# A change to a kernel

A Trainium2 kernel in raw Bass. Each change is traced through the code before it is run; then its result is given, and at the end why.

## The inputs

From the reference program:

~~~python
kernel_name = 'mk_xattn_ffn_d2_seqx_r4_6bf1f6'
~~~

The reference program's inputs, by name, type and shape:

~~~text
x: float32 [16, 128, 512]
ctx_2048: float32 [16, 128, 512]
L0_xattn_Wi: float32 [1536, 16]
L0_xattn_bi: float32 [16]
L0_xattn_Wf: float32 [1536, 16]
L0_xattn_bf: float32 [16]
L0_xattn_ln_scale: float32 [512]
L0_ffn_rms_weight: float32 [512]
L0_ffn_router_w: float32 [512, 8]
L0_ffn_w_gate: float32 [8, 512, 256]
L0_ffn_w_up: float32 [8, 512, 256]
L0_ffn_w_down: float32 [8, 256, 512]
L0_ffn_sw_gate: float32 [512, 256]
L0_ffn_sw_up: float32 [512, 256]
L0_ffn_sw_down: float32 [256, 512]
L1_xattn_q_w: float32 [512, 2048]
L1_xattn_q_b: float32 [2048]
L1_xattn_k_w: float32 [512, 2048]
L1_xattn_k_b: float32 [2048]
L1_xattn_v_w: float32 [512, 2048]
L1_xattn_v_b: float32 [2048]
L1_xattn_ki_w: float32 [512, 2048]
L1_xattn_ki_b: float32 [2048]
L1_xattn_vi_w: float32 [512, 2048]
L1_xattn_vi_b: float32 [2048]
L1_xattn_o_w: float32 [2048, 512]
L1_xattn_o_b: float32 [512]
L1_xattn_nq_s: float32 [2048]
L1_xattn_nkt_s: float32 [2048]
L1_xattn_nki_s: float32 [2048]
L1_ffn_weight: float32 [512, 512]
L1_ffn_bias: float32 [512]
~~~

## The kernel

This version passes the check below. Parts that the changes do not touch are left out, as marked.

~~~python
from contextlib import ExitStack
import numpy as np
import concourse.bass as bass
from concourse import mybir
F32 = mybir.dt.float32
F32R = mybir.dt.float32r
BF16 = mybir.dt.bfloat16
U32 = mybir.dt.uint32
ALU = mybir.AluOpType
ACT = mybir.ActivationFunctionType
AX = mybir.AxisListType.X
P = 128
B, S, D = 16, 128, 512
T = B * S
# ... lines 15 to 17 left out
N = GB * S
H0, DH0 = 16, 32
E, F = 8, 256
FC = F // P
TILES = 2 * T // P + E - 1
# ... lines 23 to 28 left out
        self.eng, self.sem, self.base, self.done, self.i, self.per = eng, sem, 0, 0, 0, 0
# ... lines 30 to 38 left out
class Phase:
# ... lines 40 to 49 left out
    def sb(self, name, shape, dt=F32):
        return self.stack.enter_context(self.nc.sbuf_tensor(f"{self.name}_{name}", shape, dt))
    def sem(self, name):
        self.sems.append(self.nc.alloc_semaphore(name=f"{self.name}_{name}"))
        return self.sems[-1]
    def hold(self, eng, sem):
        eng.sem_inc(sem, 1)
# ... lines 57 to 60 left out
def three_passes(nc, out, lead_l, trail_l, lead_r, trail_r, first, last):
    nc.tensor.matmul(out, lead_l, lead_r, start=first, stop=False)
    nc.tensor.matmul(out, lead_l, trail_r, start=False, stop=False)
    return nc.tensor.matmul(out, trail_l, lead_r, start=False, stop=last)
# ... lines 65 to 101 left out
def gates(nc, K, M, ctx_dram, Wi, bi, Wf, bf):
    with Phase(nc, "gates") as ph:
        sb, sem = ph.sb, ph.sem
# ... lines 105 to 109 left out
        keep = sb("keep", [32, GB, S])
# ... lines 111 to 127 left out
        held_act = sem("held_act")
        block = ph.block()
        ps = K.ps
# ... lines 131 to 156 left out
        def _(act):
# ... lines 158 to 163 left out
            def body(g, first):
                for c in range(C):
                    act.wait_ge(turned, FIRST + g * (2 * C) + c + 1)
                    ph.hold(act, held_act)
                    nc.scalar.activation(M.ctxT[:, c, bass.ds(g * N, N)], ps[:, c, :], ACT.Copy).then_inc(cT_done, 1)
# ... lines 169 to 181 left out
            nc.scalar.activation(M.g[0:32, :], grow[:], ACT.Copy).then_inc(g_lead, 1)
            for kind in range(2):
                act.wait_ge(nat_T, kind + 1)
                nc.scalar.activation(M.nat[:, kind].rearrange("p g b h -> p (g b) h"),
                                     ps[:, kind, :].rearrange("p (n h) -> p n h", h=32)[:, :, 0:H0],
                                     ACT.Copy).then_inc(nat_done, 1)
# ... lines 188 to 190 left out
        def _(dve):
# ... lines 192 to 203 left out
            def decays(g):
                cols = bass.ds(g * N, N)
                dve.wait_ge(sp_done, g + 1)
                nc.vector.tensor_tensor(logf[:], f_min[32:64, :], f_abs[32:64, :], ALU.subtract).then_inc(logf_done, 1)
# ... lines 208 to 234 left out
            nc.vector.tensor_tensor(M.g[32:64, :], grow[:], M.g[0:32, :].bitcast(F32), ALU.subtract).then_inc(g_trail, 1)
# ... lines 236 to 268 left out
def heads(nc, K, M, ctx_dram, ln_scale, blank_dram):
# ... lines 270 to 272 left out
    with Phase(nc, "heads") as ph:
        sb, sem = ph.sb, ph.sem
# ... lines 275 to 298 left out
        held_act, held_pool, held_pe, held_sp, held_dve = (
            sem("held_act"), sem("held_pool"), sem("held_pe"), sem("held_sp"), sem("held_dve"))
# ... lines 301 to 310 left out
        ps = K.ps
# ... lines 312 to 378 left out
        def _(act):
            act.wait_ge(masks, 1)
            act.wait_ge(qz_blank, 1)
            nc.scalar.activation(pick[:], ident2[:], ACT.Copy).then_inc(pick_done, 1)
            def keys(g, c):
                nc.scalar.activation(kT[:, c, :], M.ctxT[:, c, bass.ds(g * N, N)], ACT.Copy).then_inc(kT_done, 1)
            def query(g, h):
                c, j = divmod(h, 4)
                r = slice(32 * j, 32 * j + 32)
                nc.scalar.activation(qz[r, c % 2, j, :], M.xnT[r, c, bass.ds(g * N, N)], ACT.Copy).then_inc(qz_done, 1)
# ... lines 389 to 397 left out
            def pair(g, k):
                act.wait_ge(pv, g * PER + 2 * k + 2)
                if k == 0 and not (isinstance(g, int) and g == 0):
                    act.wait_ge(norm_done, FIRST + g - 1)
                ph.hold(act, held_act)
                nc.scalar.activation(hraw[:, bass.ds(half(g), 1), :, 2 * k:2 * k + 2, :].rearrange("p a b j e -> p (a b) j e"),
                                     ps[:, 2 + k % 2, 0:GB * 2 * (DH0 + 1)].rearrange("p (b j e) -> p b j e", b=GB, j=2),
                                     ACT.Copy).then_inc(h_done, 1)
# ... lines 406 to 409 left out
            def square(g):
                act.wait_ge(centred, g + 1)
                act.wait_ge(res_done, FIRST + g)
                ph.hold(act, held_act)
# ... lines 414 to 417 left out
            def body(g, first):
                for n in range(PER):
                    exp(g, n + 2, first)
                    if n % 2 == 0:
                        if n:
                            pair(g, n // 2 - 1)
                        elif not first:
                            pair(g - 1, PAIRS - 1)
                    if n % 4 == 2:
                        act.wait_ge(qk, g * PAIRS + (n // 4) * 2 + 2)
                        ph.hold(act, held_act)
                        keys(after(g, PER)[0], n // 4)
                    if n or not first:
                        act.wait_ge(qk, g * PAIRS + (n - 1) // 4 * 2 + 2)
                        ph.hold(act, held_act)
# ... lines 433 to 447 left out
            with act.Fori(1, G) as g:
                body(g, False)
            pair(G - 1, PAIRS - 1)
# ... lines 451 to 455 left out
        def _(dve):
            own = Own(dve, own_dve)
            def argument(g, n):
                g1, h = after(g, n)
                dve.wait_ge(gb, g * PER + n + 1)
                nc.vector.tensor_tensor(arg[:, n % 2], M.nat[:, 0, bass.ds(g1, 1), :, h:h + 1].rearrange("p a b h -> p (a b) h")
                                        .broadcast_to([P, GB, S]),
                                        ps[:, n % 2, :].rearrange("p (b s) -> p b s", b=GB),
                                        ALU.subtract).then_inc(arg_done, 1)
# ... lines 465 to 504 left out
            with dve.Fori(1, G) as g:
# ... lines 506 to 537 left out
        def _(pe):
# ... lines 539 to 583 left out
            with pe.Fori(1, G) as g:
# ... lines 585 to 594 left out
def turn(nc, K, ph, block, stage, lead, trail, ctx_dram=None, rms=None, logits=None, router=None, normal=None):
    sb, sem = ph.sb, ph.sem
# ... lines 597 to 603 left out
    loaded_w, own_dve, held, held_act = sem("turn_loaded_w"), sem("turn_own_dve"), sem("turn_held"), sem("turn_held_act")
# ... lines 605 to 610 left out
    ps = K.ps
    @block.sync
    def _(sp):
        if rms is not None:
            sp.dma_start(wcol[:], rms.rearrange("(c p) -> p c", p=P), allow_slow_non_contiguous=True).then_inc(loaded_w, 16)
            sp.dma_start(rw[:], router.rearrange("(c p) e -> p c e", p=P)).then_inc(loaded_w, 16)
            with sp.Fori(0, G // 2) as i:
# ... lines 618 to 631 left out
    def _(dve):
# ... lines 633 to 635 left out
        own = Own(dve, own_dve)
# ... lines 637 to 644 left out
        def stage_rows(i, q):
# ... lines 646 to 649 left out
            for b in range(GB):
                g4 = (i * 2 + q) * GB + b
                ins = nc.vector.tensor_scalar(
                    stage[:, q, b, :], K.x[:, bass.ds(g4, 1), :].rearrange("p a d -> p (a d)"),
                    mv[:, bass.ds(g4, 1), 0:1].rearrange("p a d -> p (a d)"), scale[:, bass.ds(g4, 1)],
                    ALU.subtract, ALU.mult)
            ins.then_inc(staged, 1)
        def body(i, more):
            for q in range(2):
                cols = bass.ds((i * 2 + q) * N, N)
                for c in range(C):
                    dve.wait_ge(lead_done, i * (2 * C) + q * C + c + 1)
                    src = ps[:, c + 4 * q, :] if rms is None else plain[:, q, c, :]
                    nc.vector.tensor_tensor(trail[:, c, cols], src, lead[:, c, cols].bitcast(F32),
                                            ALU.subtract).then_inc(trail_done, 1)
# ... lines 665 to 669 left out
        with dve.Fori(0, G // 2 - 1) as i:
# ... lines 671 to 673 left out
    def _(act):
# ... lines 675 to 679 left out
        with act.Fori(0, G // 2) as i:
            for q in range(2):
                cols = bass.ds((i * 2 + q) * N, N)
                for c in range(C):
                    act.wait_ge(turned, i * (2 * C) + q * C + c + 1)
                    if rms is None:
                        ph.hold(act, held_act)
                        nc.scalar.activation(lead[:, c, cols], ps[:, c + 4 * q, :], ACT.Copy).then_inc(lead_done, 1)
                    else:
# ... lines 689 to 693 left out
                        ph.hold(act, held_act)
                        nc.scalar.activation(lead[:, c, cols], plain[:, q, c, :], ACT.Copy).then_inc(lead_done, 1)
            if rms is not None:
                for q in range(2):
                    act.wait_ge(logit_mm, 2 + i * 2 + q + 1)
                    ph.hold(act, held_act)
# ... lines 700 to 703 left out
    def _(pe):
        pe.sem_inc(logit_mm, 2)
        with pe.Fori(0, G // 2) as i:
# ... lines 707 to 733 left out
def choose(nc, K, R, ph, block, bank, logits):
    sb, sem = ph.sb, ph.sem
# ... lines 736 to 741 left out
    number = sb("number", [P, B, E])
    tile_number = sb("tile_number", [P, TILES + 1, E])
    tile_size = sb("tile_size", [P, E, B])
    before = sb("before", [P, P])
    keep = sb("keep", [P, E, B])
# ... lines 747 to 755 left out
    passed = sb("passed", [P, TILES + 1, E])
    whose = sb("whose", [P, TILES + 1])
# ... lines 758 to 762 left out
    def _(pool):
        iota = lambda t, pattern: nc.gpsimd.iota(t[:], pattern=pattern, base=0, channel_multiplier=0,
                                                 allow_small_or_imprecise_dtypes=True)
        iota(number, [[0, B], [1, E]])
        iota(tile_number, [[1, TILES + 1], [0, E]])
        iota(tile_size, [[0, E], [P, B]])
        nc.gpsimd.memset(keep[:], 1.0).then_inc(blank, 1)
# ... lines 770 to 772 left out
        nc.gpsimd.memset(keep[:, :, 0:1], 0.0).then_inc(numbered, 1)
# ... lines 774 to 778 left out
    def _(dve):
        own = Own(dve, own_dve)
        wide = lambda v: v.unsqueeze(2).broadcast_to([P, B, E])
        own(nc.vector.tensor_reduce(row[:], logits[:], AX, ALU.max))
        nc.vector.tensor_tensor(logits[:], logits[:], wide(row[:]), ALU.subtract).then_inc(shifted, 1)
# ... lines 784 to 795 left out
        for j in range(2):
            ins = nc.vector.tensor_tensor(chosen[:, j], number[:], wide(pos[:, :, j]), ALU.is_equal)
# ... lines 798 to 806 left out
        own(nc.vector.tensor_tensor_scan(flat(incl), flat(keep), flat(count), 0.0, ALU.mult, ALU.add))
        nc.vector.tensor_tensor(excl[:], incl[:], count[:], ALU.subtract)
# ... lines 809 to 811 left out
        own(nc.vector.tensor_tensor(base[:], tiles_incl[:], tiles[:], ALU.subtract))
# ... lines 813 to 824 left out
        own(nc.vector.tensor_tensor(passed[:], tiles_incl[:].unsqueeze(1).broadcast_to([P, TILES + 1, E]),
# ... lines 826 to 829 left out
    def counts(pe):
        pe.wait_ge(both_done, 1)
        pe.wait_ge(numbered, 1)
        flat = both[:].rearrange("p b e -> p (b e)")
        nc.tensor.matmul(counts_of[:, 0], before[:], flat, start=True, stop=True)
        nc.tensor.matmul(counts_of[:, 1], K.ones[:], flat, start=True, stop=True).then_inc(counted, 1)
    return counts, placed, slots_done
SHARED = 2 * C * F + FC * D
def shared_weights(nc, ph, block, raw, weights):
    loaded = ph.sem("shared_loaded")
    @block.gpsimd
    def _(pool):
        for w, at, n in zip(weights, (0, C * F, 2 * C * F), (C * F, C * F, FC * D)):
# ... lines 843 to 845 left out
def shared_expert(nc, K, R, lead, trail, normal, logits, rows_dram, raw):
    CH = SHARED // 512
    UP, DOWN = C * F, 2 * C * F
    with Phase(nc, "shared") as ph:
        sb, sem = ph.sb, ph.sem
        wl = sb("wl", [P, CH * 512], F32R)
        wt = sb("wt", [P, CH * 512], F32R)
        gated = sb("gated", [P, FC, N])
        hid = sb("hid", [P, FC, N])
        hl = sb("hl", [P, 2, FC, N], F32R)
        ht = sb("ht", [P, 2, FC, N], F32R)
        wl_done, wt_done, sorted_rows = sem("wl_done"), sem("wt_done"), sem("sorted_rows")
        gu, silu_done, hid_done, hl_done, ht_done = sem("gu"), sem("silu_done"), sem("hid_done"), sem("hl_done"), sem("ht_done")
        down, acc_done = sem("down"), sem("acc_done")
        block = ph.block()
        ps = K.ps
        @block.scalar
        def _(act):
            for k in range(CH):
                cols = slice(k * 512, (k + 1) * 512)
                nc.scalar.activation(wl[:, cols], raw[:, cols], ACT.Copy).then_inc(wl_done, 1)
        @block.vector
        def _(dve):
            for k in range(CH):
                dve.wait_ge(wl_done, k + 1)
                cols = slice(k * 512, (k + 1) * 512)
                nc.vector.tensor_tensor(wt[:, cols], raw[:, cols], wl[:, cols].bitcast(F32), ALU.subtract
                                        ).then_inc(wt_done, 1)
        counts, placed, slots_done = choose(nc, K, R, ph, block, 7, logits)
# ... lines 875 to 886 left out
        def _(act):
            for u in range(G):
                for f in range(FC):
                    act.wait_ge(gu, 2 * u + f + 1)
                    if u:
                        act.wait_ge(hid_done, 2 * u + f - 1)
                    nc.scalar.activation(gated[:, f, :], ps[:, 2 * f, :], ACT.Silu).then_inc(silu_done, 1)
                for f in range(FC):
                    act.wait_ge(hid_done, 2 * u + f + 1)
                    if u >= 2:
                        act.wait_ge(down, 4 * (u - 1))
                    nc.scalar.activation(hl[:, u % 2, f, :], hid[:, f, :], ACT.Copy).then_inc(hl_done, 1)
        @block.vector
        def _(dve):
            def add(u):
                for b in range(GB):
                    dve.wait_ge(down, 4 * u + b + 1)
                    xb = K.x[:, u * GB + b, :]
                    nc.vector.tensor_tensor(xb, xb, ps[:, 4 + b, :], ALU.add).then_inc(acc_done, 1)
            for u in range(G):
                for f in range(FC):
                    dve.wait_ge(silu_done, 2 * u + f + 1)
                    if u:
                        dve.wait_ge(ht_done, 2 * u)
                    nc.vector.tensor_tensor(hid[:, f, :], gated[:, f, :], ps[:, 2 * f + 1, :],
                                            ALU.mult).then_inc(hid_done, 1)
                for f in range(FC):
                    dve.wait_ge(hl_done, 2 * u + f + 1)
                    dve.wait_ge(hid_done, 2 * u + f + 1)
                    nc.vector.tensor_tensor(ht[:, u % 2, f, :], hid[:, f, :], hl[:, u % 2, f, :].bitcast(F32),
                                            ALU.subtract).then_inc(ht_done, 1)
# ... lines 918 to 921 left out
        def _(pe):
            def up(u):
                cols = slice(u * N, (u + 1) * N)
                for f in range(FC):
                    if u:
                        pe.wait_ge(hid_done, 2 * u + f - 1)
                    for bank, at in ((2 * f, 0), (2 * f + 1, UP)):
                        if u == 0:
                            pe.wait_ge(wt_done, 4 if at else 2)
                        for c in range(C):
                            w = slice(at + c * F + f * P, at + c * F + (f + 1) * P)
                            ins = three_passes(nc, ps[:, bank, :], wl[:, w], wt[:, w], lead[:, c, cols],
                                               trail[:, c, cols], c == 0, c == C - 1)
                    ins.then_inc(gu, 1)
                    if u == 0 and f == 0:
                        counts(pe)
            def down_product(u):
                pe.wait_ge(ht_done, 2 * u + 2)
                for b in range(GB):
# ... lines 941 to 947 left out
                    for f in range(FC):
                        w = slice(DOWN + f * D, DOWN + (f + 1) * D)
                        ins = three_passes(nc, ps[:, 4 + b, :], hl[:, u % 2, f, rows], ht[:, u % 2, f, rows],
                                           wl[:, w], wt[:, w], f == 0, f == FC - 1)
                    ins.then_inc(down, 1)
# ... lines 953 to 957 left out
def routed_experts(nc, K, R, rows_dram, hid_dram, y_dram, rms, weights):
    GU, DN = C * 2 * F, FC * D
    HALF = GU // 2
    FIRST_EXPERTS = E // 2
    DEEP = 4
    ALL_READY = 8
    with Phase(nc, "routed") as ph:
        sb, sem = ph.sb, ph.sem
        w = sb("w", [P, E, 2, GU], F32R)
        wd = w[:].rearrange("p e k n -> p (e k n)")[:, 0:E * 2 * DN].rearrange("p (e k n) -> p e k n", e=E, k=2)
        raw = sb("raw", [P, 2, GU])
        raw_dn = raw[:].rearrange("p k (q n) -> p (k q) n", n=DN)
        rows = sb("rows", [P, DEEP, D])
        h = rows[:, 0:2]
        gated = rows[:, 2].rearrange("p (k n) -> p k n", k=2)
        hid = rows[:, 3].rearrange("p (k n) -> p k n", k=2)
# ... lines 974 to 993 stand in the diff
        ps = K.ps
        def number(t):
            return t[0] * 4 + t[1]
        def move(t, d):
            m = t[1] + d
            return t[0] + m // 4, m % 4
        def pair(t):
            return t[0] * 2 + t[1] // 2
        def counts(t, least):
            return not isinstance(t[0], int) or number(t) >= least
        def slots(eng, slot, skip=0):
            for m in range(skip, 3):
                slot((0, m))
            with eng.Fori(0, (TILES - 3) // 4) as k:
                for m in range(3, 7):
                    slot((k + m // 4, m % 4))
        LAST = ((TILES - 1) // 4, (TILES - 1) % 4)
        def load_gate_up(eng, e, loaded):
            for w_in, where in ((weights[0], 0), (weights[1], F)):
                eng.dma_start(raw[:, e % 2].rearrange("p (c f) -> p c f", f=2 * F)[:, :, where:where + F],
# ... lines 1014 to 1018 left out
        def _(sp):
            def load_rows(t):
                n = number(t)
                if counts(t, 2):
                    sp.wait_ge(turned, n - 1)
                    ph.hold(sp, held_sp)
                sp.dma_start(h[:, t[1] % 2, :], rows_dram[bass.ds(n * P, P), :]).then_inc(h_loaded[t[1] % 2], 16)
            load_rows((0, 0))
            load_gate_up(sp, 0, raw_loaded)
            load_rows((0, 1))
            load_gate_up(sp, 1, raw_loaded)
            for e in range(2, FIRST_EXPERTS):
                sp.wait_ge(ready, e - 1)
                load_gate_up(sp, e, raw_loaded)
            slots(sp, load_rows, skip=2)
# ... lines 1034 to 1044 stand in the diff
                sp.wait_ge(y_done, n + 1)
                ph.hold(sp, held_sp)
                sp.dma_start(y_dram[bass.ds(n * P, P), :], rows[:, m, :]).then_inc(y_stored[m], 16)
            for m in range(DEEP):
                load_ring((0, m))
            store_y((0, 0))
            for m in range(4, 7):
                load_ring((1, m - 4))
                store_y((0, m - 3))
            with sp.Fori(1, TILES // 4) as k:
# ... lines 1055 to 1057 left out
            for m in range(3):
                store_y((TILES // 4, m))
            for m in range(DEEP):
                sp.wait_ge(y_stored[m], (TILES - m + DEEP - 1) // DEEP * 16)
        @block.gpsimd
        def _(pool):
            def cut_by_pool(to, src, n):
# ... lines 1065 to 1068 left out
                for c in cols[:-1]:
                    nc.gpsimd.tensor_tensor(to[:, 1, c], src[:, c], to[:, 0, c].bitcast(F32), ALU.subtract
                                            ).then_inc(own_pool, 1)
                c = cols[-1]
                return n + 2 * len(cols) - 1, nc.gpsimd.tensor_tensor(to[:, 1, c], src[:, c], to[:, 0, c].bitcast(F32),
                                                                       ALU.subtract)
# ... lines 1075 to 1088 left out
            for e in range(4):
                if e % 2 == 0:
                    pool.wait_ge(gu, (e // 2 + 1) * (T // P) + 1)
# ... lines 1092 to 1097 left out
        def _(act):
            act.dma_start(wcol[:], rms.rearrange("(c p) -> p c", p=P), allow_slow_non_contiguous=True).then_inc(col_loaded, 16)
            nc.scalar.activation(K.scrap[:], K.ones[:, 0:1], ACT.Silu)
            def cut_gate_up(e):
                act.wait_ge(raw_loaded[e % 2], (e // 2 + 1) * 32)
                for k in range(2):
                    cols = slice(k * HALF, (k + 1) * HALF)
                    nc.scalar.activation(w[:, e, 0, cols], raw[:, e % 2, cols], ACT.Copy).then_inc(lead_cut, 1)
            def lead_of(t):
                n, par = number(t), t[1] % 2
                act.wait_ge(turned, n + 1)
                if counts(t, 2):
                    act.wait_ge(gu, n - 1)
                ph.hold(act, held_act)
                for c in range(C):
                    ins = nc.scalar.activation(lead[:, par, c, :], ps[:, par, c * P:(c + 1) * P], ACT.Copy,
                                               scale=wcol[:, c:c + 1])
                ins.then_inc(lead_done, 1)
            def silu(t):
                n, par = number(t), t[1] % 2
                act.wait_ge(gu, n + 1)
                if counts(t, 2):
# ... lines 1120 to 1146 stand in the diff
            act.wait_ge(col_loaded, 16)
            lead_of((0, 0))
# ... lines 1149 to 1162 stand in the diff
                if counts(t, DEEP):
# ... lines 1164 to 1179 stand in the diff
                for k in range(2):
                    cols = slice(k * HALF, (k + 1) * HALF)
                    dve.wait_ge(lead_cut, 2 * e + k + 1)
                    ins = nc.vector.tensor_tensor(w[:, e, 1, cols], raw[:, e % 2, cols], w[:, e, 0, cols].bitcast(F32),
                                                  ALU.subtract)
                ins.then_inc(ready, 1)
            def trail_of(t):
                n, par = number(t), t[1] % 2
                dve.wait_ge(lead_done, n + 1)
                for c in range(C):
                    ins = nc.vector.scalar_tensor_tensor(trail[:, par, c, :], ps[:, par, c * P:(c + 1) * P], wcol[:, c:c + 1],
                                                         lead[:, par, c, :].bitcast(F32), ALU.mult, ALU.subtract)
                ins.then_inc(trail_done, 1)
            def hidden(t):
                n, par = number(t), t[1] % 2
                dve.wait_ge(silu_done, n + 1)
                if counts(t, 2):
                    dve.wait_ge(hid_turned, n - 1)
# ... lines 1198 to 1212 stand in the diff
            dve.wait_ge(col_loaded, 16)
            trail_of((0, 0))
# ... lines 1215 to 1221 stand in the diff
                if e == 4:
# ... lines 1223 to 1229 stand in the diff
                return pe.value_load(R.expert[0:1, bass.ds(number(t), 1)], min_val=0, max_val=E - 1)
            def turn_rows(t):
                n, par = number(t), t[1] % 2
                pe.wait_ge(h_loaded[par], pair(t) * 16 + 16)
                if counts(t, 2):
                    pe.wait_ge(trail_done, n - 1)
                for c in range(C):
                    ins = nc.tensor.transpose(ps[:, par, c * P:(c + 1) * P], h[:, par, c * P:(c + 1) * P], K.ident[:])
                ins.then_inc(turned, 1)
            def gate_up(t, e):
                n, par = number(t), t[1] % 2
                pe.wait_ge(ready, e + 1)
                pe.wait_ge(trail_done, n + 1)
                if counts(t, 2):
                    pe.wait_ge(hid_done, n - 1)
                own = lambda k, c: w[:, bass.ds(e, 1), k, c * 2 * F:(c + 1) * 2 * F].rearrange("p a n -> p (a n)")
                for c in range(C):
                    ins = three_passes(nc, ps[:, 2 + par, :], lead[:, par, c, :], trail[:, par, c, :], own(0, c),
                                       own(1, c), c == 0, c == C - 1)
                    if c == 1 and counts(t, 1):
                        turn_hidden(move(t, -1))
                ins.then_inc(gu, 1)
            def turn_hidden(t):
# ... lines 1253 to 1259 stand in the diff
            def down_product(t, e):
                n, m = number(t), t[1]
                if n < ALL_READY:
# ... lines 1263 to 1274 stand in the diff
                e = expert_of(t)
                turn_rows(move(t, 1))
                gate_up(t, e)
            turn_rows((0, 0))
            for m in range(3):
                up_slot((0, m))
            with pe.Fori(0, (TILES - 7) // 4) as k:
                for m in range(3, 7):
                    up_slot((k + m // 4, m % 4))
            for m in range(3, 7):
                t = ((TILES - 7) // 4 + m // 4, m % 4)
                e = expert_of(t)
                if t != LAST:
                    turn_rows(move(t, 1))
                gate_up(t, e)
            for n in range(TILES):
                t = (n // 4, n % 4)
                down_product(t, expert_of(t))
                if n == 1:
                    turn_hidden(LAST)
def combine(nc, K, R, y_dram, L, w_dram):
    RING = 4
    with Phase(nc, "combine") as ph:
# ... lines 1298 to 1306 left out
        ps = K.ps
# ... lines 1308 to 1320 left out
        def _(act):
            act.wait_ge(loaded, 16)
            nc.scalar.activation(size[:], w[:], ACT.Abs, accum_out=rows[:]).then_inc(abs_done, 1)
            for c in range(C):
                act.wait_ge(turned, c + 1)
                nc.scalar.activation(L.ternT[:, c, :], ps[:, c, :], ACT.Copy).then_inc(copied, 1)
# ... lines 1327 to 1339 left out
        def _(dve):
# ... lines 1341 to 1348 left out
            def threes():
                nc.vector.scalar_tensor_tensor(flat(tern), flat(w), edge[:, 0:1], flat(low), ALU.is_gt, ALU.subtract
# ... lines 1351 to 1369 left out
def project(nc, K, name, lead, trail, ctx_dram, w_dram, b_dram, out_dram, rstd, ahead=()):
    W2 = 2 * P
    with Phase(nc, name) as ph:
        sb, sem = ph.sb, ph.sem
# ... lines 1374 to 1384 left out
        held_act, held_sp, ahead_loaded = sem("held_act"), sem("held_sp"), sem("ahead_loaded")
        block = ph.block()
        ps = K.ps
# ... lines 1388 to 1390 left out
        def _(sp):
            def load(pair):
                sp.dma_start(raw[:], w_dram[:, bass.ds(pair * W2, W2)].rearrange("(c p) n -> p c n", p=P)
# ... lines 1394 to 1398 left out
            with sp.Fori(0, H1 // 4) as i:
                for p in range(2):
                    sp.wait_ge(wt_done, (i * 2 + p + 1) * 2)
                    ph.hold(sp, held_sp)
# ... lines 1403 to 1409 left out
        def _(pool):
            def cut(pair, p):
                pool.wait_ge(raw_loaded, (pair + 1) * 16)
# ... lines 1413 to 1417 left out
            with pool.Fori(0, H1 // 4) as i:
                for p in range(2):
                    pool.wait_ge(product, FIRST + i * UN + 8 * p)
                    cut(i * 2 + p + 1, 1 - p)
        @block.scalar
        def _(act):
# ... lines 1424 to 1426 left out
            for k in range(2):
                nc.scalar.activation(halves(k)(wl[:, 0]), halves(k)(raw[:]), ACT.Copy).then_inc(wl_done, 1)
            act.wait_ge(bias_loaded, 16)
            with act.Fori(0, H1 // 4) as i:
                for n in range(UN):
# ... lines 1432 to 1436 left out
                    ph.hold(act, held_act)
# ... lines 1438 to 1440 left out
                    ph.hold(act, held_act)
# ... lines 1442 to 1452 left out
        def _(dve):
            for first in (acc_done,):
                dve.sem_inc(first, FIRST)
            def cut(pair, p):
                for k in range(2):
                    dve.wait_ge(wl_done, pair * 2 + k + 1)
                    nc.vector.tensor_tensor(halves(k)(wt[:, p]), halves(k)(raw[:]), halves(k)(wl[:, p]).bitcast(F32),
                                            ALU.subtract).then_inc(wt_done, 1)
            cut(0, 0)
            dve.wait_ge(blank, 1)
            with dve.Fori(0, H1 // 4) as i:
                for n in range(UN):
# ... lines 1465 to 1469 left out
                    if n % 8 == 1:
                        p = n // 8
                        dve.wait_ge(product, FIRST + i * UN + 8 * p)
                        cut(i * 2 + p + 1, 1 - p)
# ... lines 1474 to 1476 left out
        def _(pe):
# ... lines 1478 to 1480 left out
            with pe.Fori(0, H1 // 4) as i:
                for n in range(UN):
# ... lines 1483 to 1489 left out
                    for c in range(C):
                        ins = three_passes(nc, ps[:, n % 8, :], wl[:, p, c, w], wt[:, p, c, w], lead[:, c, cols],
# ... lines 1492 to 1498 left out
def values(nc, K, lead, trail, w_dram, v_dram):
    with Phase(nc, "values") as ph:
        sb, sem = ph.sb, ph.sem
# ... lines 1502 to 1511 left out
        ps = K.ps
        QUADS = H1 // 4
        @block.sync
        def _(sp):
# ... lines 1516 to 1522 left out
            with sp.Fori(0, QUADS // 2) as i:
                for p in range(2):
                    sp.wait_ge(wt_done, (i * 2 + p + 1) * C)
                    ph.hold(sp, held_sp)
# ... lines 1527 to 1538 left out
        def _(pool):
            def cut(quad, p):
# ... lines 1541 to 1544 left out
            with pool.Fori(0, QUADS // 2) as i:
                for p in range(2):
                    pool.wait_ge(product, FIRST + i * 2 * B + B * p)
                    cut(i * 2 + p + 1, 1 - p)
# ... lines 1549 to 1551 left out
        def _(act):
            for first in (even_done,):
                act.sem_inc(first, FIRST)
            for c in range(C):
                act.wait_ge(first_loaded[c], 16)
                nc.scalar.activation(wl[:, 0, c, :], raw[:, c, :], ACT.Copy).then_inc(wl_done, 1)
            with act.Fori(0, QUADS // 2) as i:
                for n in range(2 * B):
                    p, b = divmod(n, B)
                    if b % 2 == 0:
# ... lines 1562 to 1564 left out
                        nc.scalar.activation(slot(b)(out), ps[:, n % 8, :].rearrange("p (h e) -> p h e", h=4),
                                             ACT.Copy).then_inc(even_done, 1)
            row_stats.root(act)
        @block.vector
        def _(dve):
            for first in (odd_done,):
                dve.sem_inc(first, FIRST)
            def cut(quad, p, c):
                dve.wait_ge(wl_done, quad * C + c + 1)
                nc.vector.tensor_tensor(wt[:, p, c, :], raw[:, c, :], wl[:, p, c, :].bitcast(F32),
                                        ALU.subtract).then_inc(wt_done, 1)
            for c in range(C):
                cut(0, 0, c)
            with dve.Fori(0, QUADS // 2) as i:
                for n in range(2 * B):
                    p, b = divmod(n, B)
                    if b % 2 == 1:
# ... lines 1582 to 1588 left out
                        if b in (3, 5, 7, 9):
                            cut(i * 2 + p + 1, 1 - p, (b - 3) // 2)
            row_stats.deviations(dve)
        @block.tensor
        def _(pe):
            for first in (product,):
                pe.sem_inc(first, FIRST)
            with pe.Fori(0, QUADS // 2) as i:
                for n in range(2 * B):
# ... lines 1598 to 1602 left out
                    for c in range(C):
                        ins = three_passes(nc, ps[:, n % 8, :], lead[:, c, rows], trail[:, c, rows], wl[:, p, c, :],
# ... lines 1605 to 1617 left out
def attend(nc, K, A, q_dram, k_dram, v_dram, rq, rk):
    QUADS = H1 // 4
    IT = G * QUADS
    with Phase(nc, "attend") as ph:
        sb, sem = ph.sb, ph.sem
# ... lines 1623 to 1642 left out
        own_dve, row_done, held_sp, held_act = sem("own_dve"), sem("row_done"), sem("held_sp"), sem("held_act")
# ... lines 1644 to 1647 left out
        def blocks(eng, body):
            body(0, 0, True, False)
            body(1, 1, False, False)
            with eng.Fori(1, IT // 2 - 1) as i:
# ... lines 1652 to 1657 left out
        ps = K.ps
        @block.sync
        def _(sp):
# ... lines 1661 to 1676 left out
            with sp.Fori(1, IT) as it:
                for what, j in (("qk", 0), ("qk", 1), ("qk", 2), ("v", 0), ("qk", 3), ("v", 1), ("v", 2), ("v", 3)):
                    if what == "qk":
                        sp.wait_ge(scores, (it - 1) * 4 + j + 1)
                        ph.hold(sp, held_sp)
                        load_qk(it, j)
                    else:
                        sp.wait_ge(mixed, (it - 1) * 4 + j + 1)
                        ph.hold(sp, held_sp)
                        load_v(it, j)
        @block.gpsimd
        def _(pool):
            with pool.Fori(0, G) as g:
# ... lines 1690 to 1693 left out
        def _(act):
            for first in (exp_done, probT_done,):
                act.sem_inc(first, FIRST)
            for i in range(QUADS):
                at = slice(i * 4, i * 4 + 4)
                nc.scalar.activation(wol[:, at, :], A.raw[:, at, :], ACT.Copy).then_inc(wol_done, 1)
            for g in range(G):
                act.wait_ge(spread, g + 1)
                nc.scalar.activation(rkb[:, g * N:(g + 1) * N], ps[:, g, :], ACT.Copy).then_inc(rkb_done, 1)
            nc.scalar.activation(K.scrap[:], K.ones[:, 0:1], ACT.Exp)
            def softmax(it, j):
                n, g = it * 4 + j, group(it)
                act.wait_ge(max_done, n + 1)
                ph.hold(act, held_act)
# ... lines 1708 to 1712 left out
            def turned(it, j):
                act.wait_ge(prob_T, it * 4 + j + 1)
                nc.scalar.activation(probT[:, j % 2, :], ps[:, 2 + j % 2, :], ACT.Copy).then_inc(probT_done, 1)
            def head(it, par, j):
                act.wait_ge(mixed, it * 4 + j + 1)
                ph.hold(act, held_act)
# ... lines 1719 to 1738 left out
        def _(dve):
# ... lines 1740 to 1742 left out
            for i in range(QUADS):
                dve.wait_ge(wol_done, i + 1)
                at = slice(i * 4, i * 4 + 4)
                nc.vector.tensor_tensor(wot[:, at, :], A.raw[:, at, :], wol[:, at, :].bitcast(F32), ALU.subtract
# ... lines 1747 to 1771 left out
            def rest(it, par, j):
                dve.wait_ge(ol_done, it * 4 + j + 1)
                nc.vector.scalar_tensor_tensor(ot[:, par, j, :], ps[:, 4 + j % 2, :], vbias[:, bass.ds(quad_of(it) * 4 + j, 1)],
                                               ol[:, par, j, :].bitcast(F32), ALU.add, ALU.subtract).then_inc(ot_done, 1)
# ... lines 1776 to 1820 left out
        def _(pe):
# ... lines 1822 to 1856 left out
            def output(it, par, b):
# ... lines 1858 to 1864 left out
                for j in range(4):
                    w = bass.ds(quad_of(it) * 4 + j, 1)
                    ins = three_passes(nc, ps[:, 6 + b % 2, :], ol[:, par, j, rows], ot[:, par, j, rows],
# ... lines 1868 to 1888 left out
def ternary(nc, K, L, b_dram, out):
    with Phase(nc, "ternary") as ph:
        sb, sem = ph.sb, ph.sem
# ... lines 1892 to 1897 left out
        ps = K.ps
        all_turned = turn(nc, K, ph, block, stage, lead, trail)
        @block.sync
        def _(sp):
            sp.dma_start(bias[:], b_dram.partition_broadcast(P)).then_inc(loaded, 16)
            with sp.Fori(0, G - 1) as g:
# ... lines 1904 to 1911 left out
        def _(pool):
            pool.wait_ge(loaded, 16)
            all_turned(pool)
            with pool.Fori(0, G) as g:
# ... lines 1916 to 1919 left out
        def _(dve):
            with dve.Fori(0, G) as g:
# ... lines 1922 to 1940 left out
    pass
class Kept:
    pass
def operands(ph):
    return ph.sb("lead", [P, C, T], F32R), ph.sb("trail", [P, C, T], F32R)
def two_layers(nc, a, out):
    q_dram = nc.dram_tensor("q_heads", [H1, P, T], F32).ap()
    k_dram = nc.dram_tensor("k_heads", [H1, P, T], F32).ap()
# ... lines 1949 to 1955 stand in the diff
        K.x = kept("x_kept", [P, B, D])
        K.ident, K.ones = kept("ident", [P, P]), kept("ones", [P, P])
        K.eps5, K.eps6 = kept("eps5", [P, 1]), kept("eps6", [P, 1])
        K.scrap = kept("scrap", [P, 1])
        rq, rk = kept("rq", [P, B]), kept("rk", [P, B])
        K.ps = stack.enter_context(nc.psum_tensor("banks", [P, 8, 512], F32))
        R = Routing()
        R.weight = kept("weight", [P, 2, B])
        R.slot = stack.enter_context(nc.sbuf_tensor("slot", [P, 2, B], U32))
        R.expert = stack.enter_context(nc.sbuf_tensor("expert", [P, TILES + 1], U32))
# ... lines 1966 to 1974 left out
        with Phase(nc, "of_x1") as ph:
# ... lines 1976 to 1978 left out
            with Phase(nc, "turn_x1") as sub:
                block = sub.block()
                shared_weights(nc, sub, block, raw, [a[f"L0_ffn_sw_{n}"] for n in ("gate", "up", "down")])
# ... lines 1982 to 1984 left out
        routed_experts(nc, K, R, rows_dram, hid_dram, y_dram, a["L0_ffn_rms_weight"],
                       [a[f"L0_ffn_w_{n}"] for n in ("gate", "up", "down")])
# ... lines 1987 to 2003 left out
def kernel(**inputs):
# ... lines 2005 to 2008 left out
    for name in _INS:
        v = np.ascontiguousarray(inputs[name])
        arrays[f"in_{name}"] = v
        args[name] = nc.dram_tensor(f"in_{name}", v.shape, mybir.dt.from_np(v.dtype), kind="ExternalInput").ap()
    out = nc.dram_tensor("out", (B, S, D), F32, kind="ExternalOutput").ap()
    two_layers(nc, args, out)
    return run_bass_kernel_spmd(nc, [arrays], core_ids=[0]).results[0]["out"]
~~~

## The check

Each version is built for the chip and then run in the instruction-level simulator with its race detector on. The run must end, and the outputs must be finite and agree with the reference within bounds. A version can fail by a data race, a semaphore race, a deadlock, NaN or inf, wrong values, a read of memory that it has not written, or a refusal by the build. The simulator fills memory that was never written with NaN and refuses most reads of bytes that still belong to an earlier tile.

## Change 1, to the kernel above

~~~diff
--- before.py
+++ after.py
@@ -974,20 +974,22 @@
         wcol = sb("wcol", [P, C])
         lead = sb("lead", [P, 2, C, P], F32R)
         trail = sb("trail", [P, 2, C, P], F32R)
-        cut = sb("cut", [P, 2, 2, FC, P], F32R)
-        ring = sb("ring", [P, DEEP, 2, FC, P], F32R)
+        hidT = sb("hidT", [P, 2, F])
+        ring = sb("ring", [P, DEEP, F])
+        hl = sb("hl", [P, 2, FC, P], F32R)
+        ht = sb("ht", [P, 2, FC, P], F32R)
         raw_loaded = [sem("raw_loaded0"), sem("raw_loaded1")]
         late_loaded = [sem("late_loaded0"), sem("late_loaded1")]
         dn_loaded = [sem(f"dn_loaded{k}") for k in range(4)]
         h_loaded = [sem("h_loaded0"), sem("h_loaded1")]
-        cut_stored = [sem("cut_stored0"), sem("cut_stored1")]
+        hidT_stored = [sem("hidT_stored0"), sem("hidT_stored1")]
         ring_loaded = [sem(f"ring_loaded{k}") for k in range(DEEP)]
         y_stored = [sem(f"y_stored{k}") for k in range(DEEP)]
         col_loaded, lead_cut, ready, own_pool = sem("col_loaded"), sem("lead_cut"), sem("ready"), sem("own_pool")
         dn_lead, dn_ready = sem("dn_lead"), sem("dn_ready")
         turned, lead_done, trail_done = sem("turned"), sem("lead_done"), sem("trail_done")
-        gu, silu_done, hid_done, hid_turned, hl_done, ht_done = (
-            sem("gu"), sem("silu_done"), sem("hid_done"), sem("hid_turned"), sem("hl_done"), sem("ht_done"))
+        gu, silu_done, hid_done, hid_turned, hidT_done, hl_done, ht_done = (
+            sem("gu"), sem("silu_done"), sem("hid_done"), sem("hid_turned"), sem("hidT_done"), sem("hl_done"), sem("ht_done"))
         down, y_done = sem("down"), sem("y_done")
         held_act, held_sp = sem("held_act"), sem("held_sp")
         block = ph.block()
@@ -1034,11 +1036,11 @@
             def load_ring(t):
                 n, m = number(t), t[1]
                 if counts(t, DEEP):
-                    sp.wait_ge(down, n - DEEP + 1)
+                    sp.wait_ge(ht_done, n - DEEP + 1)
                     ph.hold(sp, held_sp)
-                sp.wait_ge(cut_stored[m % 2], pair(t) * 16 + 16)
+                sp.wait_ge(hidT_stored[m % 2], pair(t) * 16 + 16)
                 ph.hold(sp, held_sp)
-                sp.dma_start(ring[:, m].rearrange("p k f s -> p (k f s)").bitcast(F32),
+                sp.dma_start(ring[:, m],
                              hid_dram[bass.ds(n, 1)].rearrange("n p f -> p (n f)")).then_inc(ring_loaded[m], 16)
             def store_y(t):
                 n, m = number(t), t[1]
@@ -1120,27 +1122,26 @@
                     act.wait_ge(hid_done, n - 1)
                 ph.hold(act, held_act)
                 nc.scalar.activation(gated[:, par, :], ps[:, 2 + par, 0:F], ACT.Silu).then_inc(silu_done, 1)
-            def hidden_lead(t):
+            def keep_hidden(t):
                 n, par = number(t), t[1] % 2
                 act.wait_ge(hid_turned, n + 1)
                 if counts(t, 2):
-                    act.wait_ge(cut_stored[par], pair(t) * 16)
+                    act.wait_ge(hidT_stored[par], pair(t) * 16)
                 ph.hold(act, held_act)
-                nc.scalar.activation(cut[:, par, 0], ps[:, 4 + par, 0:F].rearrange("p (f s) -> p f s", f=FC),
-                                     ACT.Copy).then_inc(hl_done, 1)
-            def store_cut(t):
+                nc.scalar.activation(hidT[:, par], ps[:, 4 + par, 0:F], ACT.Copy).then_inc(hidT_done, 1)
+            def store_hidden(t):
                 n, par = number(t), t[1] % 2
-                act.wait_ge(ht_done, n + 1)
+                act.wait_ge(hidT_done, n + 1)
                 ph.hold(act, held_act)
-                act.dma_start(hid_dram[bass.ds(n, 1)].rearrange("n p f -> p (n f)"),
-                              cut[:, par].rearrange("p k f s -> p (k f s)").bitcast(F32)).then_inc(cut_stored[par], 16)
+                act.dma_start(hid_dram[bass.ds(n, 1)].rearrange("n p f -> p (n f)"), hidT[:, par]
+                              ).then_inc(hidT_stored[par], 16)
             def slot(t):
                 if counts(t, 1):
                     lead_of(t)
                 if counts(t, 3):
-                    store_cut(move(t, -3))
+                    store_hidden(move(t, -3))
                 if counts(t, 2):
-                    hidden_lead(move(t, -2))
+                    keep_hidden(move(t, -2))
                 if counts(t, 1):
                     silu(move(t, -1))
             cut_gate_up(0)
@@ -1149,14 +1150,21 @@
             for e in range(1, FIRST_EXPERTS):
                 cut_gate_up(e)
             slots(act, slot)
-            store_cut(move(LAST, -2))
-            hidden_lead(move(LAST, -1))
+            store_hidden(move(LAST, -2))
+            keep_hidden(move(LAST, -1))
             silu(LAST)
-            store_cut(move(LAST, -1))
+            store_hidden(move(LAST, -1))
             act.wait_ge(gu, TILES)
             for e in range(4, E):
                 act.wait_ge(dn_loaded[e % 4], 32)
                 nc.scalar.activation(wd[:, e, 0], raw_dn[:, e % 4], ACT.Copy).then_inc(dn_lead, 1)
+            def hidden_lead(t):
+                n, m = number(t), t[1]
+                act.wait_ge(ring_loaded[m], t[0] * 16 + 16)
+                if counts(t, 2):
+                    act.wait_ge(down, n - 1)
+                ph.hold(act, held_act)
+                nc.scalar.activation(hl[:, m % 2].rearrange("p f s -> p (f s)"), ring[:, m], ACT.Copy).then_inc(hl_done, 1)
             def keep(t):
                 n, m = number(t), t[1]
                 act.wait_ge(down, n + 1)
@@ -1164,16 +1172,23 @@
                     act.wait_ge(y_stored[m], t[0] * 16)
                 ph.hold(act, held_act)
                 nc.scalar.activation(rows[:, m, :], ps[:, (6 + m) % 8, :], ACT.Copy).then_inc(y_done, 1)
-            def keep_slot(t):
-                keep(t)
-                if t == (0, 3):
-                    hidden_lead(LAST)
-                    store_cut(LAST)
+            hidden_lead((0, 0))
+            hidden_lead((0, 1))
             for m in range(7):
-                keep_slot((m // 4, m % 4))
-            with act.Fori(1, TILES // 4) as k:
+                keep((m // 4, m % 4))
+                hidden_lead(move((m // 4, m % 4), 2))
+                if m == 3:
+                    keep_hidden(LAST)
+                    store_hidden(LAST)
+            with act.Fori(1, (TILES - 7) // 4) as k:
                 for m in range(3, 7):
                     keep((k + m // 4, m % 4))
+                    hidden_lead(move((k + m // 4, m % 4), 2))
+            for n in range(TILES // 4 * 4 - 1, TILES):
+                t = (n // 4, n % 4)
+                keep(t)
+                if n + 2 < TILES:
+                    hidden_lead(move(t, 2))
         @block.vector
         def _(dve):
             def cut_gate_up(e):
@@ -1198,15 +1213,16 @@
                 nc.vector.tensor_tensor(hid[:, par, :], gated[:, par, :], ps[:, 2 + par, F:2 * F], ALU.mult
                                         ).then_inc(hid_done, 1)
             def hidden_trail(t):
-                n, par = number(t), t[1] % 2
+                n, m = number(t), t[1]
                 dve.wait_ge(hl_done, n + 1)
-                nc.vector.tensor_tensor(cut[:, par, 1], ps[:, 4 + par, 0:F].rearrange("p (f s) -> p f s", f=FC),
-                                        cut[:, par, 0].bitcast(F32), ALU.subtract).then_inc(ht_done, 1)
+                if counts(t, 2):
+                    dve.wait_ge(down, n - 1)
+                nc.vector.tensor_tensor(ht[:, m % 2].rearrange("p f s -> p (f s)"), ring[:, m],
+                                        hl[:, m % 2].rearrange("p f s -> p (f s)").bitcast(F32), ALU.subtract
+                                        ).then_inc(ht_done, 1)
             def slot(t):
                 if counts(t, 1):
                     trail_of(t)
-                if counts(t, 2):
-                    hidden_trail(move(t, -2))
                 if counts(t, 1):
                     hidden(move(t, -1))
             cut_gate_up(0)
@@ -1215,7 +1231,6 @@
             for e in range(1, FIRST_EXPERTS):
                 cut_gate_up(e)
             slots(dve, slot)
-            hidden_trail(move(LAST, -1))
             hidden(LAST)
             for e in range(4, E):
                 dve.wait_ge(dn_lead, e - 3)
@@ -1223,7 +1238,11 @@
                     dve.wait_ge(dn_ready, 4)
                 nc.vector.tensor_tensor(wd[:, e, 1], raw_dn[:, e % 4], wd[:, e, 0].bitcast(F32), ALU.subtract
                                         ).then_inc(dn_ready, 1)
-            hidden_trail(LAST)
+            for m in range(3):
+                hidden_trail((0, m))
+            with dve.Fori(0, (TILES - 3) // 4) as k:
+                for m in range(3, 7):
+                    hidden_trail((k + m // 4, m % 4))
         @block.tensor
         def _(pe):
             def expert_of(t):
@@ -1253,7 +1272,7 @@
                 n, par = number(t), t[1] % 2
                 pe.wait_ge(hid_done, n + 1)
                 if counts(t, 2):
-                    pe.wait_ge(ht_done, n - 1)
+                    pe.wait_ge(hidT_done, n - 1)
                 for f in range(FC):
                     ins = nc.tensor.transpose(ps[:, 4 + par, f * P:(f + 1) * P], hid[:, par, f * P:(f + 1) * P], K.ident[:])
                 ins.then_inc(hid_turned, 1)
@@ -1263,12 +1282,12 @@
                     pe.wait_ge(dn_ready, e + 1)
                 elif n == ALL_READY:
                     pe.wait_ge(dn_ready, E)
-                pe.wait_ge(ring_loaded[m], t[0] * 16 + 16)
+                pe.wait_ge(ht_done, n + 1)
                 if counts(t, DEEP):
                     pe.wait_ge(y_done, n - DEEP + 1)
                 own = lambda k, f: wd[:, bass.ds(e, 1), k, f * D:(f + 1) * D].rearrange("p a n -> p (a n)")
                 for f in range(FC):
-                    ins = three_passes(nc, ps[:, (6 + m) % 8, :], ring[:, m, 0, f, :], ring[:, m, 1, f, :], own(0, f),
+                    ins = three_passes(nc, ps[:, (6 + m) % 8, :], hl[:, m % 2, f, :], ht[:, m % 2, f, :], own(0, f),
                                        own(1, f), f == 0, f == FC - 1)
                 ins.then_inc(down, 1)
             def up_slot(t):
@@ -1949,7 +1968,7 @@
     v_dram = nc.dram_tensor("v_heads", [H1, S, B, DH1], F32).ap()
     rows_dram = nc.dram_tensor("sorted_rows", [(TILES + 1) * P, D], F32).ap()
     y_dram = nc.dram_tensor("sorted_y", [TILES * P, D], F32).ap()
-    hid_dram = nc.dram_tensor("sorted_hidden", [TILES, P, 2 * F], F32).ap()
+    hid_dram = nc.dram_tensor("sorted_hidden", [TILES, P, F], F32).ap()
     with ExitStack() as stack:
         kept = lambda name, shape: stack.enter_context(nc.sbuf_tensor(name, shape, F32))
         K = Kept()
~~~

### Trace

1. Hunks in order.
- Buffers: `cut` goes; `hidT` [P,2,F], a smaller `ring` [P,4,F], `hl` and `ht` [P,2,FC,P] come in.
- Semaphores: `cut_stored` becomes `hidT_stored`, and `hidT_done` is new.
- SP `load_ring`: waits `ht_done` in place of `down`; moves F columns.
- ACT slots: `keep_hidden` and `store_hidden` copy bank 4+par to `hidT` and store it.
- ACT tail: a new `hidden_lead` reads `ring` into `hl`; the keep loops are rewritten.
- DVE: `hidden_trail` leaves the slots, moves after the down-weight cuts, and makes `ht` from `ring` and `hl`.
- PE: `turn_hidden` waits `hidT_done`; `down_product` waits `ht_done` and reads `hl`/`ht`.
- DRAM: `hid_dram` is [TILES,P,F].

2. Constants. T = 2048, so TILES = 32 + 7 = 39, and LAST = (9, 2), tile 38, par 0. F = 256, FC = 2. Old buffers: 4096 + 8192 = 12288 bytes per partition. New: hidT 2048, ring 4096, hl 2048, ht 2048, that is 10240. Space shrinks.

3. Shapes and operands. `hidT[:, par]`, `ring[:, m]` and `hid_dram[bass.ds(n, 1)].rearrange("n p f -> p (n f)")` are all [128,256] F32, so neither DMA casts. The transposes put half f at columns `f * P:(f + 1) * P`, and `hl[...].rearrange("p f s -> p (f s)")` has the same order. `hl` and `ht` are F32R written by ACT and DVE, as the matmul operands need; `hl` is bitcast to F32 for the subtraction. The two SBUF inputs of `hidden_trail` both start at partition 0, which avoids the different-quadrant hang in the Trainium skill's VectorE page. Every byte of `hl[m % 2]` and `ht[m % 2]` is written before PE reads that slot.

4. Do the ACT loops cover each tile once? `keep`: range(7) gives 0..6; `Fori(1, 8)` gives 4k+3..4k+6, so 7..10 at k=1 and 31..34 at k=7; the tail range(35, 39) gives 35..38. `hidden_lead`: 0 and 1, then n+2 after each keep, so 2..8, then 9..36, then 37 and 38 behind `if n + 2 < TILES`. That is 39 of each, in order. DVE `hidden_trail`: 0..2, then `Fori(0, 9)` gives 3..38. Counts agree.

5. The slots. `slot(38)` does store 35, keep 36, silu 37. After it come `store_hidden` 36, `keep_hidden` 37, `silu` 38, `store_hidden` 37. `keep_hidden(37)` wants `hid_turned` 38, which `turn_hidden(37)` inside `gate_up(38)` supplies. That transpose wants `hidT_done` >= 36, tile 35, kept in slot 37. A middle trip, t=10: PE `turn_hidden(9)` wants `hid_done` 10 and `hidT_done` 8; ACT kept tile 7 in slot 9. `hid_done` 10 needs `silu(9)`, which stands behind `keep_hidden(8)`, which needs `hid_turned` 9 from `gate_up(9)`. All sources lie earlier, so no cycle forms.

6. Reuse of `hidT`. `keep_hidden(n)` waits `act.wait_ge(hidT_stored[par], pair(t) * 16)`. For tile 38, pair is 19, and the even tiles 0..36 make 19 stores. The next store on the same semaphore comes only after that wait, so two DMAs never share one count. `store_hidden` waits `hidT_done` n+1, a completed ACT write, so issue order alone is not relied upon.

7. PSUM banks 4 and 5. Only ACT's `keep_hidden` reads them now. PE's overwrite for tile n waits `pe.wait_ge(hidT_done, n - 1)`, meaning tile n-2 has been read. Could DVE meet ACT in a bank? The new `hidden_trail` reads SBUF only, and `hidden` reads bank 2+par after `silu_done`. A bank conflict is removed, if anything.

8. The ring. `load_ring(n)` for n >= 4 waits `ht_done` >= n-3, so tile n-4's subtraction has ended. DVE got there by `dve.wait_ge(hl_done, n + 1)`, so ACT's read of the same ring slot has ended as well. Both readers are covered. `ring_loaded[m]` has one DMA in flight: ACT waits `t[0] * 16 + 16` before the reading that permits the next load. For tile 4 this is 32, for tile 38 it is 160, ten loads into slot 2 (2, 6, ..., 38). The DRAM row read is behind `hidT_stored[m % 2]` at `pair(t) * 16 + 16`.

9. `hl` and `ht` reuse. Tile n overwrites the slot of n-2; both writers wait `down` >= n-1, so the matmuls of n-2 are complete. Is DVE's read of `hl` for n-2 finished too? PE issued those matmuls after `pe.wait_ge(ht_done, n + 1)` for tile n-2, so `down` n-1 implies `ht_done` n-1. PE's reading of `hl` is ordered through the same chain ACT → `hl_done` → DVE → `ht_done` → PE.

10. Can the tail deadlock? ACT sequence: lead 0, lead 1, keep 0, lead 2, keep 1, lead 3, keep 2, lead 4, keep 3, lead 5, `keep_hidden(LAST)`, `store_hidden(LAST)`. SP: loads 0..3, store 0, load 4, store 1, load 5, store 2, load 6, store 3. Lead 4 needs load 4, which needs store 0's `y_done` >= 1 (keep 0) and `ht_done` >= 1; both precede. Lead 5 needs load 5, behind store 1 (keep 1) and `ht_done` >= 2. Down 0 needs lead 0 and trail 0 only, besides weights. Down 4 needs `y_done` >= 1. The order of SP's loop at lines 1055 to 1057 is left out; if it continues the printed pattern, load n stands behind store n-4, while lead n stands behind keep n-2, so SP stays ahead.

11. The down weights. DVE's trails now all come after its cuts of experts 4..7, which wait `dn_lead`, and ACT makes those copies before `hidden_lead((0, 0))`. These cuts wait for loads and for `dn_ready` 4 from the pool; no printed line makes them wait for `down`, `y_done` or a trail. The pool's own lines are left out in part and unchanged.

12. LAST. PE runs `turn_hidden(LAST)` after down 1, with `hid_done` 39 and `hidT_done` 37 met: tiles 0..36. Does `keep((0, 3))` destroy `hid`, which is `rows[:, 3]`, first? It waits `down` >= 4; the transposes precede down 2 and 3 on PE, and the Trainium skill's TensorE page states that matmuls complete in program order. `keep((0, 2))` destroys `gated`, whose last DVE reading ended at `hid_done` 39, before that transpose. `keep_hidden(LAST)` waits `hid_turned` 39 and bank 4 is not used by down (banks 6, 7, 0, 1). SP's load 38 wants `hidT_stored[0]` 320: 20 even stores, the last at keep 3. No cycle.

13. Removed names. The printed lines no longer use `cut[...]` as a buffer or `cut_stored`; `hl_done` and `ht_done` each have one incrementing engine, ACT and DVE. Left-out lines could hold another use, but no printed line suggests it.

14. Weighing. No fault was met. The riskiest new access is the overwriting of a `ring` slot by `load_ring` with two engine readers; `sp.wait_ge(ht_done, n - DEEP + 1)` closes it, because `hidden_trail` itself waits on `hl_done`. Residual risk lies in the unseen SP and pool lines. The forecast is a pass.

Verdict before the run: it passes the check (chance of passing: 89 in 100).

### Result

The version passed the check.

## Why change 1 passed

A near version deadlocked:

~~~text
DeadlockException: Deadlock detected!
simulate(): machine quiescent with 5 timeline(s) still parked — deadlock:
  The program has branches, so an instruction said to be still to come may never run.
  Core 0: ACT is stuck at I-6540 (EventSemaphore, just before kernel.py:1167): routed_ring_loaded3 (Sem115) is 144 and must be >= 160. Everything found on this core that adds to it has run; SP I-6028 (DMACopy, kernel.py:1043) is the last in program order.
[cut]
~~~

From that version to this one:

~~~diff
--- before.py
+++ after.py
@@ -1181,5 +1181,5 @@
                     keep_hidden(LAST)
                     store_hidden(LAST)
-            with act.Fori(1, (TILES - 3) // 4) as k:
+            with act.Fori(1, (TILES - 7) // 4) as k:
                 for m in range(3, 7):
                     keep((k + m // 4, m % 4))
~~~

The easiest place to break is the end of ACT's look-ahead: `hidden_lead(move((k + m // 4, m % 4), 2))` reads two tiles past the one just kept. With TILES = 39, `with act.Fori(1, (TILES - 7) // 4) as k:` runs k = 1..7, keeping tiles 7..34 and leading 9..36. The final Python loop keeps 35..38, and `if n + 2 < TILES:` stops the lead at tile 38.

The near version has `(TILES - 3) // 4`, so k also takes 8. That trip keeps 35..38 and leads 37, 38, 39 and 40. Tile 39 does not exist; as (9, 3) it makes `act.wait_ge(ring_loaded[m], t[0] * 16 + 16)` wait for 160 on slot 3. That slot receives tiles 3, 7, ..., 35, nine loads, which is 144. The message says the same: `routed_ring_loaded3` "is 144 and must be >= 160", with all that adds to it already run.

The rule comes from the code (each load adds 16) and the message. ACT would likewise wait for ever on a chip, since no further load of that slot is issued (not run).

The trace in hindsight. The forecast was right. Step 4 decided it: it counted keeps and leads over all three loops and closed the lead on `if n + 2 < TILES`, the very boundary the near version oversteps. 

Step 10 rested partly on SP's loop, which is left out, and said so. Step 11 rested on unseen pool lines for `dn_ready`, and step 13 on left-out lines for the removed names. The passing run settles these doubts for the simulator: the run ends, no race is reported and the names resolve. It settles nothing about the chip.

To carry over. When a loop gains a call that works a fixed number of tiles ahead, recount its last trip with the look-ahead added, and compare the largest semaphore value waited for with 16 times the number of loads that slot ever receives.
